# A change to a kernel

A Trainium2 kernel in raw Bass. Each change is traced through the code before it is run; then its result is given, and at the end why.

## The inputs

From the reference program:

~~~python
kernel_name = 'mk_prb_d1_jaxref_r8_92d24f'
~~~

The reference program's inputs, by name, type and shape:

~~~text
L0_attn_x: float32 [2, 1024, 128]
L0_attn_in_proj_w: float32 [4, 384, 128]
L0_attn_in_proj_b: float32 [4, 384]
L0_attn_out_proj_w: float32 [4, 128, 128]
L0_attn_out_proj_b: float32 [4, 128]
L0_attn_ffn1_w: float32 [4, 512, 128]
L0_attn_ffn1_b: float32 [4, 512]
L0_attn_ffn2_w: float32 [4, 128, 512]
L0_attn_ffn2_b: float32 [4, 128]
L0_attn_ln1_w: float32 [4, 128]
L0_attn_ln1_b: float32 [4, 128]
L0_attn_ln2_w: float32 [4, 128]
L0_attn_ln2_b: float32 [4, 128]
L0_attn_final_w: float32 [128]
L0_attn_final_b: float32 [128]
L0_ffn_router_w: float32 [128, 8]
L0_ffn_router_b: float32 [8]
L0_ffn_w1: float32 [8, 128, 512]
L0_ffn_b1: float32 [8, 512]
L0_ffn_w2: float32 [8, 512, 128]
L0_ffn_b2: float32 [8, 128]
~~~

## The kernel

This version passes the check below. Parts that the changes do not touch are left out, as marked.

~~~python
from contextlib import ExitStack
import concourse.bass as bass
from concourse import mybir
F32 = mybir.dt.float32
BF16 = mybir.dt.bfloat16
U32 = mybir.dt.uint32
ALU = mybir.AluOpType
ACT = mybir.ActivationFunctionType
AXX = mybir.AxisListType.X
ds = bass.ds
B, T, D, L, H, F, E = 2, 1024, 128, 4, 16, 512, 8
P = 128
HD = D // H
NT = B * T // P
TB = T // P
G = 4
UN = B * H // G
FT = F // P
ROWS = 64
EPS = 1e-5
QSCALE = float(HD) ** -0.5
Q_PARTS = ((slice(0, 3),), (slice(3, 5),), (slice(5, 6),))
K_PARTS = ((slice(0, 1), slice(4, 6)), (slice(1, 4, 2),), (slice(2, 3),))
P1_CHUNKS = [(i, h, c, 512 * c, min(512, P * (i + 1) - 512 * c))
             for i in range(TB) for c in range(1 + i // 4) for h in range(G)]
P1N = len(P1_CHUNKS)
P1L = G * TB // 2
P2_JOBS = [(qh, kt, max(512 * qh, P * kt), 512 * (qh + 1) - max(512 * qh, P * kt))
           for qh, tiles in ((0, (0, 1, 2, 3)), (1, (4, 5, 6, 7, 0, 1, 2, 3))) for kt in tiles]
JOBN = len(P2_JOBS)
DIAG = [kt >= 4 * qh for qh, kt, _, _ in P2_JOBS]
SLOTS = 2 * JOBN
PH = UN // B
CHUNKS = (("E", 0), ("X", 0), ("X", 1), ("E", 1), ("E", 2), ("E", 3))
HBUF = (0, 1, 0, 1, 0, 1)
GELUS = ((0, 10), (0, 22), (1, 7), (2, 10), (2, 17), (3, 10))
H_AT = (((0, 4), (0, 6), (0, 8), (0, 10)), ((0, 18), (0, 19), (0, 20), (0, 21)), ((1, 4), (1, 5), (1, 6), (1, 7)),
        ((2, 4), (2, 6), (2, 8), (2, 10)), ((2, 11), (2, 12), (2, 14), (2, 16)), ((3, 4), (3, 6), (3, 8), (3, 10)))
Y_AT = (((0, 23), (0, 23), (1, 0), (1, 0)), ((1, 8), (1, 8), (1, 9), (1, 9)), ((1, 11), (1, 12), (1, 13), (1, 14)),
        ((2, 18), (2, 18), (2, 19), (2, 19)), ((3, 11), (3, 11), (3, 12), (3, 12)), ((3, 15), (3, 16), (3, 17), (3, 18)))
ON_SCALAR = [(k, f) for k in (0, 3, 5) for f in range(FT)] + [(4, 2), (4, 3)]
RECIP = (0, 5)
NORM = ((0, 9), (0, 10))
STATS2, STATS1 = ((0, 13), (0, 16)), ((1, 10), (1, 15))
FINAL = ((3, 1), (3, 3))
HI, MID = ((1, 19), (1, 23)), ((1, 22), (2, 5))
# ... lines 47 to 58 left out
FIRST_PLAN, PLAN, LAST_PLAN = plan(False, True), plan(True, True), plan(True, False, turns=3, chunks=5)
START = [((), k, c) for k, c in (("ln1", 0), ("ln1", 1), ("q", 0), ("k", 0), ("q", 1), ("k", 1), ("v", 0), ("v", 1),
                                 ("turn0", 0))]
START_BANK = (7, 5, 7, 5, 7, 5, 7, 5, 7)
START_AFTER = (0, 0, 2, 2, 3, 4, 5, 6, 8)
END = [((), k, c) for k, c in
       [("h", (5, f)) for f in range(FT)] + [("y", 5), ("wo", 0), ("wo", 1), ("ln2", 0), ("ln2", 1)]
       + [("h", (k, f)) for k in (1, 2) for f in range(FT)] + [("y", 1), ("y", 2)]]
END_BANK = (0, 1, 2, 3, 7, 6, 5, 4, 3) + tuple(range(8)) + (0, 1)
END_AFTER = (0,) * 4 + (4,) * 3 + (7, 7) + (9,) * 8 + (17, 17)
def number(contents, kind, which):
    return [e[1:] for e in contents].index((kind, which))
def before(p):
    return len(START) + len(FIRST_PLAN) - len(PLAN) + len(PLAN) * p
def gelus_before(p):
    return UN // B - len(CHUNKS) + len(CHUNKS) * p
def build(nc, x, cA, rA, cB, moe, router_w, rb_b2, fin, ident, identb, iota, mask, m2, kcon, qcon, out):
    with ExitStack() as ctx:
        def sb(name, shape, dt=F32):
            return ctx.enter_context(nc.sbuf_tensor(name, shape, dt))
        def sem(name):
            return ctx.enter_context(nc.semaphore(name))
        def dram(name, shape, dt=F32):
            return nc.dram_tensor(name, shape, dt, kind="Internal").ap()
        PS = ctx.enter_context(nc.psum_tensor("PS", [P, 8, 512], F32))
        kst = dram("kst", [B, H, ROWS, T], BF16)
        qst = dram("qst", [B, H, ROWS, T], BF16)
        onum = dram("onum", [UN, G * HD, T])
        oden = dram("oden", [UN * G, T])
        orec = dram("orec", [UN * G, T])
        idf = sb("idf", [P, P])
        idb = sb("idb", [P, P], BF16)
        io8 = sb("io8", [P, E])
        mkw = sb("mkw", [P, 512])
        mk2 = sb("mk2", [P, 2, P], BF16)
        mhalf = sb("mhalf", [P, 4])
        rw = sb("rw", [P, E])
        rb = sb("rb", [P, E])
        b2e = sb("b2e", [E, D])
        finw = sb("finw", [P, 2, D])
        wA = sb("wA", [P, 3 * D + 4])
        wV = sb("wV", [P, D])
        wR = sb("wR", [P, 2, D])
        wB = sb("wB", [P, D + 2])
        NW = 2 * F + FT
        wE = [sb(f"wE{i}", [P, NW]) for i in range(3)]
        xin = sb("xin", [P, NT, D])
# ... lines 106 to 126 left out
        OT = x32[:, :, 0, :]
# ... lines 128 to 131 left out
        Kop = sb("Kop", [P, 4, 2, T], BF16)
        Qop = sb("Qop", [P, 2, 2, T], BF16)
        mx = sb("mx", [P, 2, TB, G, 2])
        negm = sb("negm", [P, 2, TB, G])
        mres = sb("mres", [P, 2, TB, G])
        mp = sb("mp", [P, 2, TB, G, 3], BF16)
        mrow = sb("mrow", [G * 3, 2, T], BF16)
        PR = sb("PR", [P, 4, 2, 512])
        osb = sb("osb", [P, 2, 512])
        den = sb("den", [P, 2, P])
        hb = sb("hb", [P, 2, FT, 512])
        names = """c_const c_x c_wA c_wB c_con c_out
            s_lnst s_lnag s_lnve s_lnrs s_lnxc s_lnT s_lnev
            s_ms s_lgp s_lg s_v8 s_i8 s_gd s_ge s_g s_gate s_gTp s_gT s_a0p s_a0
            s_hi s_r s_mid s_lo s_bias s_full s_taken s_gelu
            s_p1 s_p1m s_negm s_mpool s_vb
            s_s2 s_exp s_pv s_oev s_rc s_onT s_fin""".split()
        S = {n: sem(n) for n in names}
        c_wE = [sem(f"c_wE{i}") for i in range(2)]
        c_ldl = [sem(f"c_ldl{i}") for i in range(2)]
        c_ldr = [sem(f"c_ldr{i}") for i in range(2)]
        c_m = [[sem(f"c_m{i}{half}") for half in range(2)] for i in range(2)]
        c_o = [sem(f"c_o{i}") for i in range(2)]
        c_od = [sem(f"c_od{i}") for i in range(2)]
        c_stg = [[sem(f"c_stg{b}{half}") for half in range(2)] for b in range(B)]
        passed = sem("passed")
        c_den = [sem(f"c_den{b}") for b in range(B)]
        c_rec = [sem(f"c_rec{b}") for b in range(B)]
        c_OT = [sem(f"c_OT{b}") for b in range(B)]
        ODMA = 16 * 4
        STG = 16 * 7
        CR_EXP, CR_PV, CR_OEV = 2, 2, 1
        block = ctx.enter_context(nc.Block())
        kcov = kcon.bitcast(BF16)
        qcov = qcon.bitcast(BF16)
        xv = x.rearrange("b (t p) d -> p (b t) d", p=P)
        ov = out.rearrange("b (t p) d -> p (b t) d", p=P)
# ... lines 169 to 172 left out
        MISC = PS[:, 7, :]
        TURN = MISC.bitcast(BF16)[0:3 * G, 0:512]
        x0 = xn0T[:, :, :].rearrange("p b t -> p (b t)")
        def wait_apart(eng, semaphore, value):
            eng.wait_ge(semaphore, value)
            eng.sem_inc(passed, 1)
        def half_tiles(row, c):
            return slice(TB * row + 4 * c, TB * row + 4 * c + 4)
        @block.sync
        def _(sp):
            for h in range(2):
                sp.dma_start(xin[:, TB * h:TB * h + TB, :], xv[:, TB * h:TB * h + TB, :]).then_inc(S["c_x"], 16)
            for dst, src in ((idf[:, :], ident), (idb[:, :], identb.bitcast(BF16)), (io8[:, :], iota), (mkw[:, :], mask),
                             (mk2[:, :, :], m2.bitcast(BF16)),
                             (rw[:, :], router_w),
                             (rb[:, :], rb_b2[0:1, 0:E].to_broadcast([P, E])),
                             (b2e[:, :], rb_b2[1:1 + E, :]),
                             (finw[:, :, :], fin.unsqueeze(0).to_broadcast([P, 2, D]))):
                sp.dma_start(dst, src).then_inc(S["c_const"], 16)
            def weights_A(q):
                sp.dma_start(wA[:, :], cA[ds(q, 1), :, :].rearrange("l p n -> (l p) n")).then_inc(S["c_wA"], 16)
                sp.dma_start(wV[:, :], rA[ds(q, 1), 0, :].to_broadcast([P, D])).then_inc(S["c_wA"], 16)
                sp.dma_start(wR[:, 0, :], rA[ds(q, 1), 1, :].to_broadcast([P, D])).then_inc(S["c_wA"], 16)
            def weights_B(f):
                sp.dma_start(wB[:, :], cB[ds(f, 1), :, NW:].rearrange("l p n -> (l p) n")).then_inc(S["c_wB"], 16)
                sp.dma_start(wE[2][:, :], cB[ds(f, 1), :, 0:NW].rearrange("l p n -> (l p) n")).then_inc(S["c_wB"], 16)
                sp.dma_start(wR[:, 1, :], rA[ds(f, 1), 2, :].to_broadcast([P, D])).then_inc(S["c_wB"], 16)
            def expert(e, par):
                sp.dma_start(wE[par][:, :], moe[ds(e, 1), :, :].rearrange("l p n -> (l p) n")).then_inc(c_wE[par], 16)
            weights_A(0)
            expert(0, 0)
# ... lines 204 to 207 left out
            def load(u, par, kb, half):
                c = (c_ldl, c_ldr)[half][par]
                cols = slice(512 * half, 512 * half + 512)
                sp.dma_start(Qop[:, par, :, cols], qun[u, :, :, cols]).then_inc(c, 16)
                sp.dma_start(Kop[:, kb, :, cols], kun[u, :, :, cols]).then_inc(c, 16)
            def staging(m, row, c, parts_of):
                cols = slice(512 * c, 512 * c + 512)
                for part in parts_of:
                    wait_apart(sp, S[("s_hi", "s_mid", "s_lo")[part]], m + 1)
                    for s, dst in ((0, qfill), (1, kfill)):
                        for blocks in (Q_PARTS, K_PARTS)[s][part]:
                            n = len(range(8)[blocks])
                            sp.dma_start(dst[row, :, blocks, cols],
                                         parts[:, part, s, cols].unsqueeze(1).to_broadcast([P, n, 512]))\
                                .then_inc(c_stg[row][c], 16)
            def minus_max(n, par, half):
                wait_apart(sp, S["s_taken"], n + 1)
                cols = slice(512 * half, 512 * half + 512)
                for h in range(G):
                    r = ROWS * (h % 2) + 8 * 3 + 7
                    sp.dma_start(Qop[r:r + 17:8, par, h // 2, cols], mrow[3 * h:3 * h + 3, par, cols])\
                        .then_inc(c_m[par][half], 16)
            def outputs(u, U, qh):
                wait_apart(sp, S["s_oev"], 2 * U + qh + 1 + CR_OEV)
                cols = slice(512 * qh, 512 * qh + 512)
                sp.dma_start(oden[G * u:G * u + G, cols], osb[HD:P:32, qh, :]).then_inc(c_od[qh], 16)
                for h in range(G):
                    sp.dma_start(onum[u, HD * h:HD * h + HD, cols], osb[32 * h:32 * h + HD, qh, :])\
                        .then_inc(c_o[qh], 16)
# ... lines 237 to 245 left out
            def reciprocals_out(p, row):
                wait_apart(sp, S["s_rc"], p)
                sp.dma_start(orec[half_heads(row), :].rearrange("h (c n) -> (h c) n", n=P), den[:, row, :])\
                    .then_inc(c_rec[row], 16)
            def reciprocals_in(f, row):
                wait_apart(sp, c_rec[row], 16 * f + 16)
                sp.dma_start(rT[:, row, :], orec[half_heads(row), :].unsqueeze(1).to_broadcast([H, HD, T]))\
                    .then_inc(c_OT[row], 16)
            def half_heads(row):
                return slice(H * row, H * row + H)
            def phase(p, b, f, q, base, contents):
                row = 1 - b
                if f is not None:
                    sums_in(p, f, row)
                for j in range(PH):
                    U, u, par = PH * p + j, PH * b + j, j % 2
                    minus_max(base + number(contents, "turn%d" % j, 1), par, 1)
                    if j == 0 and f is not None:
                        reciprocals_out(p, row)
                        if b == 1:
                            wait_apart(sp, S["s_taken"], base)
                            wait_apart(sp, S["s_bias"], 4 * p)
                            weights_B(f)
                        reciprocals_in(f, row)
                    if j == 2 and q is not None:
                        staging(2 * p + 2, row, 0, (0, 1, 2))
                        staging(2 * p + 3, row, 1, (0, 1, 2))
                    outputs(u, U, 0)
                    if j == 0 and q is not None:
                        wait_apart(sp, S["s_taken"], base)
                        expert(p + 1, row)
                        if b == 1:
                            weights_A(q)
                    if j < 3 or q is not None:
                        minus_max(base + number(contents, "turn%d" % j, 0), 1 - par, 0)
                    if j < 2 or q is not None:
                        for half in range(2):
                            wait_apart(sp, S["s_s2"], 24 * U + (8, 24)[half])
                            if j == 2:
                                wait_apart(sp, c_stg[row][half], STG * (q + 1))
                            load((u + 2) % UN, par, (j + 2) % 4, half)
                    outputs(u, U, 1)
# ... lines 288 to 308 left out
        def _(pool):
            pool.memset(mhalf[:, :], -0.5).then_inc(S["s_ms"], 1)
            pool.memset(vbuf[:, :, :, :, :], 1.0).then_inc(S["s_ms"], 1)
            pool.memset(mx[:, :, :, :, :], -3.0e38).then_inc(S["s_ms"], 1)
            pool.wait_ge(S["s_ms"], 3)
            def rstd_of(idx, c):
                pool.wait_ge(S["s_lnve"], idx + 1)
                pool.tensor_tensor(rstd[:, c, :], ve[:, c, :], mhalf[:, :], ALU.pow).then_inc(S["s_lnrs"], 1)
            def split_mid(m, row, c):
                cols = slice(512 * c, 512 * c + 512)
                pool.wait_ge(S["s_hi"], m + 1)
                pool.tensor_tensor(x32[:, row, :, cols], x32[:, row, :, cols], parts[:, 0, :, cols],
                                   ALU.subtract).then_inc(S["s_r"], 1)
            def split_lo(m, row, c):
                cols = slice(512 * c, 512 * c + 512)
                pool.wait_ge(S["s_mid"], m + 1)
                pool.tensor_tensor(parts[:, 2, :, cols], x32[:, row, :, cols], parts[:, 1, :, cols],
                                   ALU.subtract).then_inc(S["s_lo"], 1)
            def add_bias(which, idx, row, c):
                pool.wait_ge(S["s_lnxc"], idx + 1)
                tiles = xr[:, half_tiles(row, c), :]
                pool.tensor_tensor(tiles, tiles, wR[:, which:which + 1, :].to_broadcast([P, 4, D]), ALU.add)\
                    .then_inc(S["s_bias"], 1)
            def values(u, par):
                pool.tensor_copy(vbuf[:, par, :, :, 0:HD],
                                 vsb[:, u, :, :].rearrange("p k (g e) -> p k g e", g=G)).then_inc(S["s_vb"], 1)
            def max_parts(U, par, half):
                n = 2 * U + half
                tiles = slice(4 * half, 4 * half + 4)
                wait_apart(pool, S["s_negm"], n + 1)
                pool.tensor_copy(mp[:, par, tiles, :, 0], negm[:, par, tiles, :]).then_inc(S["s_mpool"], 1)
                pool.wait_ge(S["s_mpool"], 4 * n + 1)
                pool.tensor_tensor(mres[:, par, tiles, :], negm[:, par, tiles, :], mp[:, par, tiles, :, 0],
                                   ALU.subtract).then_inc(S["s_mpool"], 1)
                wait_apart(pool, S["s_mpool"], 4 * n + 2)
                pool.tensor_copy(mp[:, par, tiles, :, 1], mres[:, par, tiles, :]).then_inc(S["s_mpool"], 1)
                pool.wait_ge(S["s_mpool"], 4 * n + 3)
                pool.tensor_tensor(mp[:, par, tiles, :, 2], mres[:, par, tiles, :], mp[:, par, tiles, :, 1],
                                   ALU.subtract).then_inc(S["s_mpool"], 1)
            def phase(p, b, f, q, base, contents):
                row = 1 - b
                for j in range(PH):
                    U, par = PH * p + j, j % 2
                    max_parts(U, par, 1)
                    if j == 2 and q is not None:
                        split_lo(2 * p + 2, row, 0)
                        split_mid(2 * p + 3, row, 1)
                    if j < 3 or q is not None:
                        if j == 3:
                            wait_apart(pool, S["s_taken"], base + number(contents, "v", 1) + 1)
                        wait_apart(pool, S["s_pv"], 12 * U + CR_PV)
                        values((PH * b + j + 1) % UN, 1 - par)
                    if j == 2 and q is not None:
                        split_lo(2 * p + 3, row, 1)
                    if j < 3 or q is not None:
                        max_parts(U + 1, 1 - par, 0)
                    if j == 0 and f is not None:
                        for c in range(2):
                            rstd_of(4 * p + 4 + c, c)
                        wait_apart(pool, S["c_wB"], 48 * (f + 1))
                        for c in range(2):
                            add_bias(1, 4 * p + 4 + c, row, c)
                    if j == 1:
                        for c in range(2):
                            rstd_of(4 * p + 6 + c, c)
                            if q is not None:
                                if c == 0:
                                    wait_apart(pool, S["c_wA"], 48 * (q + 1))
                                add_bias(0, 4 * p + 6 + c, row, c)
                        if q is not None:
                            split_mid(2 * p + 2, row, 0)
            for i in range(4):
                rstd_of(i, i % 2)
            split_mid(0, 0, 0)
            split_lo(0, 0, 0)
            for i in range(4, 6):
                rstd_of(i, i % 2)
            split_mid(1, 0, 1)
            split_lo(1, 0, 1)
            pool.wait_ge(S["s_taken"], number(START, "v", 1) + 1)
            values(0, 0)
            pool.wait_ge(S["c_wA"], 48)
            pool.wait_ge(S["s_lnT"], 4)
            for c in range(2):
                add_bias(0, 2 + c, 0, c)
            max_parts(0, 0, 0)
            phase(0, 0, None, 0, len(START), FIRST_PLAN)
            with pool.Fori(0, L - 1, 1) as l:
                phase(2 * l + 1, 1, l, l + 1, before(2 * l + 1), PLAN)
                phase(2 * l + 2, 0, l, l + 1, before(2 * l + 2), PLAN)
            phase(7, 1, L - 1, None, before(7), LAST_PLAN)
            for c in range(2):
                rstd_of(36 + c, c)
            for c in range(2):
                add_bias(1, 36 + c, 1, c)
            for c in range(2):
                rstd_of(38 + c, c)
        @block.scalar
        def _(act):
            act.sem_inc(S["s_exp"], CR_EXP)
            act.sem_inc(S["s_oev"], CR_OEV)
            def norm_out(n, which, layer, row, c, bank=7):
                w, at, loaded = ((wA, 3 * D, S["c_wA"]), (wB, D, S["c_wB"]))[which - 1]
                wait_apart(act, loaded, 48 * (layer + 1))
                act.wait_ge(S["s_full"], n + 1)
                act.activation(xnT[:, row, 512 * c:512 * c + 512], PS[:, bank, :], ACT.Identity, scale=w[:, at:at + 1],
                               bias=w[:, at + 1:at + 2]).then_inc(S["s_taken"], 1)
            def x0_out(k):
                act.wait_ge(S["s_lnT"], k + 1)
                act.activation(x0[:, 512 * k:512 * k + 512], PS[:, k, :], ACT.Copy).then_inc(S["s_lnev"], 1)
            def turn_out(n, U, par, half):
                act.wait_ge(S["s_full"], n + 1)
                act.activation(mrow[:, par, 512 * half:512 * half + 512], TURN, ACT.Copy).then_inc(S["s_taken"], 1)
            def h_out(n, k, f, b):
                act.wait_ge(S["s_full"], n + 1)
                w = wE[b if CHUNKS[k][0] == "E" else 2]
                act.activation(hb[:, HBUF[k], f, :], MISC, ACT.Identity, bias=w[:, 2 * F + f:2 * F + f + 1])\
                    .then_inc(S["s_taken"], 1)
            def gelu(chunk, taken):
                act.wait_ge(S["s_taken"], taken)
                act.activation(hb[:, HBUF[chunk], :, :], hb[:, HBUF[chunk], :, :], ACT.Gelu).then_inc(S["s_gelu"], 1)
            def split_hi(m, row, c, taken):
                cols = slice(512 * c, 512 * c + 512)
                act.wait_ge(S["s_taken"], taken)
                act.activation(parts[:, 0, :, cols], x32[:, row, :, cols], ACT.Copy).then_inc(S["s_hi"], 1)
            def split_mid(m, row, c):
                cols = slice(512 * c, 512 * c + 512)
                act.wait_ge(S["s_r"], m + 1)
                act.activation(parts[:, 1, :, cols], x32[:, row, :, cols], ACT.Copy).then_inc(S["s_mid"], 1)
            def exps(U, c):
                t, a = c // 2, c % 2
                n = P2_JOBS[t][3]
                act.wait_ge(S["s_s2"], 24 * U + c + 1)
                if a == 0:
                    act.wait_ge(S["s_pv"], 12 * U + t - 1 + CR_PV)
                act.activation(PR[:, c % 4, :, 0:n], PS[:, 2 * (c % 2):2 * (c % 2) + 2, 0:n], ACT.Exp)\
                    .then_inc(S["s_exp"], 1)
            def sums_out(U, qh):
                act.wait_ge(S["s_pv"], 12 * U + (4, 12)[qh] + CR_PV)
                act.wait_ge(c_od[qh], 16 * U + 16)
                act.wait_ge(c_o[qh], ODMA * U + ODMA)
                act.activation(osb[:, qh, :], PS[:, 4, :], ACT.Copy).then_inc(S["s_oev"], 1)
            def phase(p, b, f, q, base, contents):
                row = 1 - b
                for j in range(PH):
                    U, par = PH * p + j, j % 2
                    for s in range(SLOTS):
                        exps(U, s)
                        if s == 0 and not (f is None and j == 0):
                            sums_out(U - 1, 1)
                        if s == 9:
                            sums_out(U, 0)
                        for n, (spots, kind, which) in enumerate(contents):
                            if (j, s) in spots:
                                if kind[:4] == "turn" and which == 1:
                                    turn_out(base + n, U, par, 1)
                                if kind[:4] == "turn" and which == 0:
                                    turn_out(base + n, U + 1, 1 - par, 0)
                                if kind == "h" and which in ON_SCALAR:
                                    h_out(base + n, which[0], which[1], b)
                                if kind == "ln2":
                                    norm_out(base + n, 2, f, row, which)
                                if kind == "ln1":
                                    norm_out(base + n, 1, q, row, which)
                        for k in range(6):
                            if GELUS[k] == (j, s) and ("y", k) in [e[1:] for e in contents]:
                                gelu(k, base + number(contents, "h", (k, 3)) + 1)
                        for c in range(2):
                            if q is not None and HI[c] == (j, s):
                                split_hi(2 * p + 2 + c, row, c, base + number(contents, "k", c) + 1)
                            if q is not None and MID[c] == (j, s):
                                split_mid(2 * p + 2 + c, row, c)
# ... lines 481 to 493 left out
            act.wait_ge(S["s_gTp"], 1)
            act.activation(gT[:, :], PS[0:E, 0:4, :], ACT.Copy).then_inc(S["s_gT"], 1)
            turn_out(number(START, "turn0", 0), 0, 0, 0)
            phase(0, 0, None, 0, len(START), FIRST_PLAN)
# ... lines 498 to 510 left out
        def _(pe):
            pe.sem_inc(S["s_pv"], CR_PV)
            def taken(n):
                if not (isinstance(n, int) and n == 0):
                    pe.wait_ge(S["s_taken"], n)
            def turn(n, U, par, half):
                pe.wait_ge(S["s_mpool"], 4 * (2 * U + half) + 4)
                taken(n)
                for i in range(4):
                    last = pe.transpose(TURN[:, P * i:P * i + P],
                                        mp[:, par, 4 * half + i, :, :].rearrange("p g c -> p (g c)"), idb[:, :])
                last.then_inc(S["s_full"], 1)
            def norm_turn(n, idx, row, c, bank=7):
                pe.wait_ge(S["s_lnxc"], idx + 1)
                taken(n)
                for t in range(4):
                    last = pe.transpose(PS[:, bank, P * t:P * t + P], xc[:, TB * row + 4 * c + t, :], idf[:, :])
                last.then_inc(S["s_full"], 1)
            def h_piece(n, k, i, f, b, row, bank=7):
# ... lines 530 to 537 left out
                taken(n)
                pe.matmul(PS[:, bank, :], w[:, P * f:P * f + P], src, start=True, stop=True).then_inc(S["s_full"], 1)
            def y_piece(n, k, g, b, j, bank=7):
                w = wE[b if CHUNKS[k][0] == "E" else 2]
# ... lines 542 to 549 left out
            def attention_out(n, m, f, row, c, bank=7):
# ... lines 551 to 553 left out
                for t in range(4):
                    last = pe.matmul(PS[:, bank, P * t:P * t + P], OT[:, row, P * (4 * c + t):P * (4 * c + t) + P],
                                     wB[:, 0:D], start=True, stop=True)
                last.then_inc(S["s_full"], 1)
            def project(n, s, q, row, c, bank=7):
                if s == 0:
                    wait_apart(pe, S["c_wA"], 48 * (q + 1))
                taken(n)
                if s < 2:
                    last = pe.matmul(PS[:, bank, :], wA[:, D * s:D * s + D], xnT[:, row, 512 * c:512 * c + 512],
                                     start=True, stop=True)
                else:
                    for t in range(4):
                        last = pe.matmul(PS[:, bank, P * t:P * t + P], xnT[:, row, P * (4 * c + t):P * (4 * c + t) + P],
                                         wA[:, 2 * D:3 * D], start=True, stop=True)
                last.then_inc(S["s_full"], 1)
            def p1_chunk(U, par, kb, nth, k, first=False):
                i, h, c, k0, n = P1_CHUNKS[k]
                if k == 0:
                    pe.wait_ge(c_ldl[par], 32 * (nth + 1))
                if k == P1L:
                    pe.wait_ge(c_ldr[par], 32 * (nth + 1))
                if k >= 2 or not first:
                    pe.wait_ge(S["s_p1m"], P1N * U + k - 1)
                r = slice(ROWS * (h % 2), ROWS * (h % 2) + ROWS)
                pe.matmul(PS[:, 5 + k % 2, 0:n], Qop[r, par, h // 2, P * i:P * i + P],
                          Kop[r, kb, h // 2, k0:k0 + n], start=True, stop=True).then_inc(S["s_p1"], 1)
            def p2_pair(U, par, kb, nth, c):
                t, a = c // 2, c % 2
                qh, kt, q0, n = P2_JOBS[t]
                if c == 0 or c == 8:
                    pe.wait_ge(c_m[par][c // 8], 64 * (nth + 1))
                pe.wait_ge(S["s_exp"], 24 * U + c - 1 + CR_EXP)
                for j in range(2):
                    r = slice(ROWS * j, ROWS * j + ROWS)
                    last = pe.matmul(PS[:, 2 * (c % 2) + j, 0:n], Kop[r, kb, a, P * kt:P * kt + P],
                                     Qop[r, par, a, q0:q0 + n], start=True, stop=not DIAG[t])
                if DIAG[t]:
                    for side in range(2):
                        for j in range(2):
                            r = slice(ROWS * j, ROWS * j + ROWS)
                            last = pe.matmul(PS[:, 2 * (c % 2) + j, ROWS * side:ROWS * side + ROWS], mk2[r, side, :],
                                             idb[r, r], start=False, stop=side == 1)
                last.then_inc(S["s_s2"], 1)
            def p2_values(U, par, t):
                qh, kt, q0, n = P2_JOBS[t]
                if t == 0:
                    pe.wait_ge(S["s_vb"], U + 1)
                if t in (0, 4):
                    pe.wait_ge(S["s_oev"], 2 * U + qh + CR_OEV)
                pe.wait_ge(S["s_exp"], 24 * U + 2 * t + 2 + CR_EXP)
                for h in range(G):
                    last = pe.matmul(PS[32 * h:32 * h + 32, 4, q0 - 512 * qh:512], vbuf[:, par, kt, h, :],
                                     PR[:, 2 * (t % 2) + h // 2, h % 2, 0:n],
                                     start=t in (0, 4), stop=t in (3, 11))
                last.then_inc(S["s_pv"], 1)
            def phase(p, b, f, q, base, contents):
                row = 1 - b
                place = f if b == 1 else q
                g0 = 0 if f is None else gelus_before(p)
                done = [k for k in range(6) if CHUNKS[k][0] == "E" or f is not None]
                for j in range(PH):
                    U, par, nth = PH * p + j, j % 2, 2 * p + j // 2
                    more = j < 3 or q is not None
                    for s in range(SLOTS):
                        if more:
                            p1_chunk(U + 1, 1 - par, (j + 1) % 4, nth + par, 2 * s)
                        p2_pair(U, par, j, nth, s)
                        for n, (spots, kind, which) in enumerate(contents):
                            if (j, s) in spots:
                                if kind[:4] == "turn" and which == 1:
                                    turn(base + n, U, par, 1)
                                if kind[:4] == "turn" and which == 0:
                                    turn(base + n, U + 1, 1 - par, 0)
                                if kind == "h":
                                    h_piece(base + n, which[0], place if CHUNKS[which[0]][0] == "E" else f,
                                            which[1], b, row)
                                if kind == "wo":
                                    attention_out(base + n, 2 * p - 2 + which, f, row, which)
                                if kind == "ln2":
                                    norm_turn(base + n, 4 * p + 4 + which, row, which)
                                if kind == "ln1":
                                    norm_turn(base + n, 4 * p + 6 + which, row, which)
                                if kind in ("q", "k", "v"):
                                    project(base + n, "qkv".index(kind), q, row, which)
                                if kind == "y":
                                    for t in range(4):
                                        if spots[t] == (j, s):
                                            y_piece(base + n, which, g0 + done.index(which), b, t)
                        if more:
                            p1_chunk(U + 1, 1 - par, (j + 1) % 4, nth + par, 2 * s + 1)
                        if s == 0 and not (f is None and j == 0):
                            p2_values(U - 1, 1 - par, JOBN - 1)
                        if s % 2 == 1 and s >= 3:
                            p2_values(U, par, s // 2 - 1)
            pe.wait_ge(S["c_const"], 16 * 9)
            for n, (_, kind, c) in enumerate(START):
                if kind == "ln1":
                    norm_turn(START_AFTER[n], 2 + c, 0, c, START_BANK[n])
                if kind in ("q", "k", "v"):
                    project(START_AFTER[n], "qkv".index(kind), 0, 0, c, START_BANK[n])
            for k in range(4):
                pe.wait_ge(S["s_lnxc"], (1, 2, 5, 6)[k])
                for t in range(4):
                    last = pe.transpose(PS[:, k, P * t:P * t + P], xr[:, 4 * k + t, :], idf[:, :])
                last.then_inc(S["s_lnT"], 1)
            pe.wait_ge(S["s_lnev"], 4)
            for t in range(NT):
                last = pe.matmul(PS[:, 4, E * t:E * t + E], x0[:, P * t:P * t + P], rw[:, :], start=True, stop=True)
            last.then_inc(S["s_lgp"], 1)
            pe.wait_ge(S["s_taken"], 8)
            for k in range(P1N):
                p1_chunk(0, 0, 0, 0, k, first=True)
                if k == 8:
                    pe.wait_ge(S["s_gate"], 1)
                    for t in range(NT):
                        last = pe.transpose(PS[0:E, t // 4, P * (t % 4):P * (t % 4) + P], gate[:, t, :], idf[:, :])
                    last.then_inc(S["s_gTp"], 1)
                if k == 20:
                    turn(number(START, "turn0", 0), 0, 0, 0)
                if k == 24:
                    pe.wait_ge(S["s_gT"], 1)
                if k >= 24 and k % 6 == 0:
                    j = (k - 24) // 6
                    for t in range(4 * j, 4 * j + 4):
                        last = pe.matmul(PS[:, j, P * (t % 4):P * (t % 4) + P], gT[:, P * t:P * t + P], b2e[:, :],
                                         start=True, stop=True)
                    last.then_inc(S["s_a0p"], 1)
            pe.wait_ge(S["s_a0"], 4)
# ... lines 683 to 689 left out
            for n, (_, kind, which) in enumerate(END):
                after, bank = base + END_AFTER[n], END_BANK[n]
                if n == 0:
                    pe.wait_ge(S["s_oev"], 2 * L * UN + CR_OEV)
                    pe.wait_ge(S["s_p1m"], L * UN * P1N)
                if kind == "wo":
                    attention_out(after, 14 + which, L - 1, 1, which, bank)
# ... lines 697 to 704 left out
        def _(dve):
# ... lines 706 to 708 left out
            def ln_sums(idx, row, c, src):
                for t in range(4):
                    last = dve.bn_stats(st[:, c, t, :], src[:, TB * row + 4 * c + t, :])
                last.then_inc(S["s_lnst"], 1)
            def ln_mean(idx, c):
                wait_apart(dve, S["s_lnst"], idx + 1)
                for t in range(4):
                    last = dve.bn_aggr(mv[:, c, t, :], st[:, c, t, :])
                last.then_inc(S["s_lnag"], 1)
            def ln_var(idx, c):
                dve.wait_ge(S["s_lnag"], idx + 1)
                dve.tensor_scalar(ve[:, c, :], mv[:, c, :, 1], EPS, None, ALU.add).then_inc(S["s_lnve"], 1)
            def ln_stats(idx, row, c, src):
                ln_sums(idx, row, c, src)
                ln_mean(idx, c)
                ln_var(idx, c)
            def ln_apply(idx, row, c, src, dst, tiles=(0, 1, 2, 3)):
                if tiles[0] == 0:
                    dve.wait_ge(S["s_lnrs"], idx + 1)
                for t in tiles:
                    tile = TB * row + 4 * c + t
                    last = dve.tensor_scalar(dst[:, tile, :], src[:, tile, :], mv[:, c, t, 0:1],
                                             rstd[:, c, t:t + 1], ALU.subtract, ALU.mult)
                if tiles[-1] == 3:
                    last.then_inc(S["s_lnxc"], 1)
            def h_out(n, k, f, b, bank):
                dve.wait_ge(S["s_full"], n + 1)
                w = wE[b if CHUNKS[k][0] == "E" else 2]
                dve.tensor_scalar(hb[:, HBUF[k], f, :], PS[:, bank, :], w[:, 2 * F + f:2 * F + f + 1], None, ALU.add)\
                    .then_inc(S["s_taken"], 1)
# ... lines 739 to 753 left out
            def wo_out(n, biases, row, c, bank):
                wait_apart(dve, S["s_bias"], biases)
                dve.wait_ge(S["s_full"], n + 1)
                tiles = xr[:, half_tiles(row, c), :]
                dve.tensor_tensor(tiles, PS[:, bank, :].rearrange("p (t d) -> p t d", t=4), tiles, ALU.add)\
                    .then_inc(S["s_taken"], 1)
            def qk_out(n, s, row, c, bank):
                dve.wait_ge(S["s_full"], n + 1)
                dve.tensor_scalar(x32[:, row, s, 512 * c:512 * c + 512], PS[:, bank, :], wA[:, 3 * D + 2 + s:3 * D + 3 + s],
                                  QSCALE if s == 0 else 1.0, ALU.add, ALU.mult).then_inc(S["s_taken"], 1)
            def v_out(n, row, c, bank):
                dve.wait_ge(S["s_full"], n + 1)
                dve.tensor_tensor(vsb[:, 4 * row:4 * row + 4, 4 * c:4 * c + 4, :].rearrange("p g k e -> p k g e"),
                                  PS[:, bank, :].rearrange("p (k g e) -> p k g e", k=4, g=4),
                                  wV[:, :].rearrange("p (o g e) -> p o g e", o=1, g=4).to_broadcast([P, 4, 4, G * HD]),
                                  ALU.add).then_inc(S["s_taken"], 1)
# ... lines 770 to 780 left out
            def reciprocals(f, row):
                dve.wait_ge(c_den[row], 16 * f + 16)
                dve.reciprocal(den[:, row, :], den[:, row, :]).then_inc(S["s_rc"], 1)
            def normalise(f, row, c):
                cols = slice(512 * c, 512 * c + 512)
                dve.wait_ge(c_OT[row], 32 * f + 32)
                dve.tensor_tensor(OT[:, row, cols], OT[:, row, cols], rT[:, row, cols], ALU.mult)\
                    .then_inc(S["s_onT"], 1)
# ... lines 789 to 797 left out
            def maximum(U, par, k):
                i, h, c, k0, n = P1_CHUNKS[k]
                chunk = PS[:, 5 + k % 2, 0:n]
                if k0 + n == P * (i + 1):
                    wait_apart(dve, S["s_p1"], P1N * U + k + 1)
                    dve.tensor_tensor_reduce(chunk, chunk, mkw[:, 512 - n:512], 1.0, -3.0e38, ALU.add, ALU.max,
                                             mx[:, par, i, h, c:c + 1]).then_inc(S["s_p1m"], 1)
                else:
                    dve.wait_ge(S["s_p1"], P1N * U + k + 1)
                    dve.tensor_reduce(mx[:, par, i, h, c:c + 1], chunk, AXX, ALU.max).then_inc(S["s_p1m"], 1)
                if k == P1L - 1 or k == P1N - 1:
                    tiles = slice(0, 4) if k == P1L - 1 else slice(4, 8)
                    dve.wait_ge(S["s_p1m"], P1N * U + k + 1)
                    dve.tensor_reduce(negm[:, par, tiles, :], mx[:, par, tiles, :, :], AXX, ALU.max, negate=True)\
                        .then_inc(S["s_negm"], 1)
            def ln_step(idx, row, c, first, now, ready):
                (j, k), (j0, s0) = now, first
# ... lines 815 to 826 left out
            def phase(p, b, f, q, base, contents):
                row = 1 - b
                for j in range(PH):
                    U, par = PH * p + j, j % 2
                    for k in range(P1N):
                        if j < 3 or q is not None:
                            maximum(U + 1, 1 - par, k)
                        now = (j, k // 2)
                        if k % 2 == 0:
                            for n, (spots, kind, which) in enumerate(contents):
                                if spots[-1] == now and not (kind == "h" and which in ON_SCALAR):
                                    out_of_bank(base + n, kind, which, p, 4 * p, b, row)
                        for c in range(2):
                            if f is not None:
                                ln_step(4 * p + 4 + c, row, c, STATS2[c], (j, k), base + number(contents, "wo", c) + 1)
                            ln_step(4 * p + 6 + c, row, c, STATS1[c], (j, k),
                                    None if f is None else base + number(contents, "y", 1 + c) + 1)
                        if k % 2 == 0:
                            continue
                        if f is not None and now == RECIP:
                            reciprocals(f, row)
                        for c in range(2):
                            if f is not None and now == NORM[c]:
                                normalise(f, row, c)
                            if q is None and now == FINAL[c]:
                                final(row, c, 4 * p + 6 + c)
            dve.wait_ge(S["c_x"], 16 * 2)
# ... lines 854 to 856 left out
                ln_apply(c, 0, c, xin, xr)
            for c in range(2):
                dve.wait_ge(S["s_lnxc"], c + 1)
                ln_stats(2 + c, 0, c, xr)
            for c in range(2):
                ln_apply(2 + c, 0, c, xr, xc)
            for n, (_, kind, c) in enumerate(START):
                out_of_bank(n, kind, c, 0, 0, 0, 0, START_BANK[n])
            for c in range(2):
                ln_stats(4 + c, 1, c, xin)
            for c in range(2):
                ln_apply(4 + c, 1, c, xin, xr)
            dve.wait_ge(S["c_const"], 16 * 9)
            dve.wait_ge(S["s_lgp"], 1)
            dve.tensor_tensor(lg[:, :, :], PS[:, 4, 0:NT * E].rearrange("p (t e) -> p t e", e=E),
                              rb[:, :].unsqueeze(1).to_broadcast([P, NT, E]), ALU.add).then_inc(S["s_lg"], 1)
            dve.wait_ge(S["s_lg"], 1)
            for t in range(NT):
                last = dve.max(v8[:, t, :], lg[:, t, :])
            last.then_inc(S["s_v8"], 1)
            dve.wait_ge(S["s_v8"], 1)
            dve.tensor_tensor(gd[:, :], v8[:, :, 1], v8[:, :, 0], ALU.subtract).then_inc(S["s_gd"], 1)
            for t in range(NT):
                last = dve.max_index(i8[:, t, :], v8[:, t, :], lg[:, t, :])
            last.then_inc(S["s_i8"], 1)
# ... lines 882 to 900 left out
            for k in range(P1N):
                maximum(0, 0, k)
                if k >= 26 and k % 6 == 2:
                    j = (k - 26) // 6
                    dve.wait_ge(S["s_a0p"], j + 1)
# ... lines 906 to 932 left out
def bf16_bits(a):
    import numpy as np
    w = np.ascontiguousarray(a, np.float32).view(np.uint32).astype(np.uint64)
    return ((w + 0x7FFF + ((w >> 16) & 1)) >> 16).astype(np.uint16)
def bf16_parts(a, n=3):
    import numpy as np
    out = []
    r = np.asarray(a, np.float64)
    for _ in range(n):
        bits = bf16_bits(r)
        out.append(bits)
        r = r - (bits.astype(np.uint32) << 16).view(np.float32).astype(np.float64)
    return out
def constants():
    import numpy as np
    one = bf16_bits(1.0)
    pos = np.arange(P)
    mask = np.zeros((P, 512), np.float32)
    mask[:, 512 - P:] = np.where(pos[None, :] > pos[:, None], -1.0e30, 0.0)
    m2 = np.where(pos[None, None, :] > (pos % ROWS)[:, None, None] + ROWS * np.arange(2)[None, :, None], -1.0e30, 0.0)
    kcon = np.zeros((H, 8, 2, T), np.uint16)
    qcon = np.zeros((H, 8, 2, T), np.uint16)
    slopes = (2.0 ** (-0.5 * np.arange(1, H + 1))).astype(np.float32)
    for h in range(H):
        pos = slopes[h].astype(np.float64) * np.arange(T)
        for i, part in enumerate(bf16_parts(pos)):
            kcon[h, i, 0] = part
        for i, part in enumerate(bf16_parts(-pos)):
            qcon[h, i, 1] = part
        qcon[h, 0:3, 0] = one
        kcon[h, 0:3, 1] = one
        kcon[h, 3:6, 1] = one
    return dict(ident=np.eye(P, dtype=np.float32), identb=bf16_bits(np.eye(P)),
                iota=np.tile(np.arange(E, dtype=np.float32), (P, 1)),
                mask=mask, m2=bf16_bits(m2),
                kcon=kcon.reshape(H * 8, 2, T), qcon=qcon.reshape(H * 8, 2, T))
def kernel(**inputs):
    import numpy as _np
    import concourse.bacc as _bacc
    from concourse import mybir as _mybir
    from concourse.bass_utils import run_bass_kernel_spmd as _run
    a = {k.replace("L0_attn_", "a_").replace("L0_ffn_", "m_"): _np.asarray(v) for k, v in inputs.items()}
    cat = _np.concatenate
    def col(v):
        return v[..., None]
    def tiles(w):
        n = w.shape[0]
        return w.reshape(n, FT, P, D).transpose(0, 2, 1, 3).reshape(n, P, FT * D)
    bi = a["a_in_proj_b"]
    layout = dict(
        x=a["a_x"],
        cA=cat([a["a_in_proj_w"].transpose(0, 2, 1), col(a["a_ln1_w"]), col(a["a_ln1_b"]),
                col(bi[:, 0:D]), col(bi[:, D:2 * D])], axis=2),
        rA=_np.stack([bi[:, 2 * D:], a["a_out_proj_b"], a["a_ffn2_b"]], axis=1),
        cB=cat([a["a_ffn1_w"].transpose(0, 2, 1), tiles(a["a_ffn2_w"].transpose(0, 2, 1)),
                a["a_ffn1_b"].reshape(L, FT, P).transpose(0, 2, 1),
                a["a_out_proj_w"].transpose(0, 2, 1), col(a["a_ln2_w"]), col(a["a_ln2_b"])], axis=2),
        moe=cat([a["m_w1"], tiles(a["m_w2"]), a["m_b1"].reshape(E, FT, P).transpose(0, 2, 1)], axis=2),
        router_w=a["m_router_w"],
        rb_b2=cat([_np.pad(a["m_router_b"], (0, D - E))[None], a["m_b2"]], axis=0),
        fin=_np.stack([a["a_final_w"], a["a_final_b"]]),
    )
    layout.update(constants())
    nc = _bacc.Bacc("TRN2", target_bir_lowering=False, num_devices=1)
    arrays, args = {}, {}
    for name, v in layout.items():
        v = _np.ascontiguousarray(v)
        arrays[f"in_{name}"] = v
        args[name] = nc.dram_tensor(f"in_{name}", v.shape, _mybir.dt.from_np(v.dtype), kind="ExternalInput").ap()
    args["out"] = nc.dram_tensor("out_0", (B, T, D), _mybir.dt.float32, kind="ExternalOutput").ap()
    build(nc, **args)
    r = _run(nc, [arrays], core_ids=[0])
    return r.results[0]["out_0"]
~~~

## The check

Each version is built for the chip and then run in the instruction-level simulator with its race detector on. The run must end, and the outputs must be finite and agree with the reference within bounds. A version can fail by a data race, a semaphore race, a deadlock, NaN or inf, wrong values, a read of memory that it has not written, or a refusal by the build. The simulator fills memory that was never written with NaN and refuses most reads of bytes that still belong to an earlier tile. The race detector takes semaphore waits and drains, with what follows from them, as order. Queue order serves between TensorE's matmuls and transposes, except in the row-tile case below; on another engine it does not order a compute instruction's write after an earlier compute instruction's read, whatever the distance. It also counts as data races, when nothing orders them, two engines on one PSUM bank and 32-partition quadrant, reads included; two matmuls from different row tiles of one tiling mode into one bank and quadrant; and two Pool instructions in which different Q7 cores both read or both write the same 16 partitions, the cores being counted from each operand's start partition. A wait on an engine's compute instruction covers its earlier compute instructions. Most reads of SBUF or PSUM bytes last written under another tensor's name are refused, padding included.

## Change 1, to the kernel above

~~~diff
--- before.py
+++ after.py
@@ -90,7 +90,7 @@
         idb = sb("idb", [P, P], BF16)
         io8 = sb("io8", [P, E])
         mkw = sb("mkw", [P, 512])
-        mk2 = sb("mk2", [P, 2, P], BF16)
+        mk2 = sb("mk2", [P, P], BF16)
         mhalf = sb("mhalf", [P, 4])
         rw = sb("rw", [P, E])
         rb = sb("rb", [P, E])
@@ -183,7 +183,7 @@
             for h in range(2):
                 sp.dma_start(xin[:, TB * h:TB * h + TB, :], xv[:, TB * h:TB * h + TB, :]).then_inc(S["c_x"], 16)
             for dst, src in ((idf[:, :], ident), (idb[:, :], identb.bitcast(BF16)), (io8[:, :], iota), (mkw[:, :], mask),
-                             (mk2[:, :, :], m2.bitcast(BF16)),
+                             (mk2[:, :], m2.bitcast(BF16)),
                              (rw[:, :], router_w),
                              (rb[:, :], rb_b2[0:1, 0:E].to_broadcast([P, E])),
                              (b2e[:, :], rb_b2[1:1 + E, :]),
@@ -589,11 +589,8 @@
                     last = pe.matmul(PS[:, 2 * (c % 2) + j, 0:n], Kop[r, kb, a, P * kt:P * kt + P],
                                      Qop[r, par, a, q0:q0 + n], start=True, stop=not DIAG[t])
                 if DIAG[t]:
-                    for side in range(2):
-                        for j in range(2):
-                            r = slice(ROWS * j, ROWS * j + ROWS)
-                            last = pe.matmul(PS[:, 2 * (c % 2) + j, ROWS * side:ROWS * side + ROWS], mk2[r, side, :],
-                                             idb[r, r], start=False, stop=side == 1)
+                    for j in range(2):
+                        last = pe.matmul(PS[:, 2 * (c % 2) + j, 0:P], mk2[:, :], idb[:, :], start=False, stop=True)
                 last.then_inc(S["s_s2"], 1)
             def p2_values(U, par, t):
                 qh, kt, q0, n = P2_JOBS[t]
@@ -949,7 +946,7 @@
     pos = np.arange(P)
     mask = np.zeros((P, 512), np.float32)
     mask[:, 512 - P:] = np.where(pos[None, :] > pos[:, None], -1.0e30, 0.0)
-    m2 = np.where(pos[None, None, :] > (pos % ROWS)[:, None, None] + ROWS * np.arange(2)[None, :, None], -1.0e30, 0.0)
+    m2 = np.where(pos[None, :] > pos[:, None], -1.0e30, 0.0)
     kcon = np.zeros((H, 8, 2, T), np.uint16)
     qcon = np.zeros((H, 8, 2, T), np.uint16)
     slopes = (2.0 ** (-0.5 * np.arange(1, H + 1))).astype(np.float32)
~~~

### Trace

1. The diff, hunk by hunk.
   - `mk2` goes from `[P, 2, P]` to `[P, P]` BF16: 512 to 256 bytes per partition.
   - The sync constant DMA names `mk2[:, :]`. Source, semaphore `c_const` and list position stay.
   - In `p2_pair`, the four mask matmuls of a diagonal job (two sides, two row halves, 64 columns each) become two, one per `j`, with K = 128, 128 columns, banks `2 * (c % 2) + j`, `start=False, stop=True`. The last one still carries `s_s2`.
   - In `constants()`, `m2` goes from `[128, 2, 128]` to `[128, 128]`.

2. Space and constant load. SBUF use falls by 256 bytes per partition, so no space sum is needed. `bf16_bits(m2)` gives uint16 `[128, 128]`, and `m2.bitcast(BF16)` keeps that shape because the element size is equal. The destination is 128 partitions by 128 elements, so shapes agree. The tuple of constants still has nine entries: idf, idb, io8, mkw, mk2, rw, rb, b2e, finw. `pe.wait_ge(S["c_const"], 16 * 9)` stands before any START work on TensorE and needs all nine DMAs complete, since no other printed increment feeds that semaphore. Thus every byte of `mk2` and `idb` has landed, under its own name, before the first mask matmul.

3. Host-side value of `m2`. Is `pos` still the plain position vector? `pos = np.arange(P)` is set above, and the loop that rebinds `pos` to slopes comes after `m2`. Hence `m2[a, b] = -1e30` where b > a, else 0.

4. Orientation of the product. The Trainium skill's TensorE page states that a matmul computes `lhsT.T @ rhs`. Here `lhsT = mk2` and `rhs = idb`, the identity, so out[m, n] = mk2[n, m], which is -1e30 where m > n. In the score matmul the stationary operand is `Kop[..., P * kt:P * kt + P]` and the moving one is `Qop[..., q0:q0 + n]`, so m counts keys and n counts queries. For a diagonal job q0 = 128·kt, so output column 0 is query 128·kt and row 0 is key 128·kt. A key later than the query is masked, as causal attention needs.
   - Sample m = 100, n = 70. Old: side 1, k = 6 in each half, 100 > 6 + 64, masked. New: 100 > 70, masked.
   - Sample m = 64, n = 64. Old: 64 > 0 + 64 false. New: 64 > 64 false.
   - Sample m = 10, n = 100. Both give 0.

5. Is the mask added twice now that K is 128 rather than 64? In the old form each bank got one 64-row product per side: for j = 0 rows 0-63 of `mk2`, for j = 1 rows 64-127, whose contents repeat through `pos % ROWS`. Each column got its mask once. In the new form column n meets only row k = n of the identity, again once per bank. Other terms are a finite number times 0, so no NaN arises. The masked score stays about -1e30, and `ACT.Exp` takes it to 0 as before.

6. Column range and bits. `P2_JOBS` gives the diagonal jobs t = 0..3 with (q0, n) = (0,512), (128,384), (256,256), (384,128), and t = 4..7 with (512,512), (640,384), (768,256), (896,128). Jobs 8..11 have kt 0..3 with qh 1, so `DIAG` is false. The smallest n is 128, so columns 0:128 always lie inside 0:n. The score matmul has `start=True` and sets the bits for columns 0:n on all four quadrants because M = 128. The mask matmul with `start=False` therefore adds. No `start=True` into the same bank stands between: the j = 1 score goes to the neighbouring bank. The 128-column output is 512 bytes, within one bank. The PSUM page says `last_mm` has no effect, and the group is closed once in any case.

7. Row tiles. Does the full-height mask matmul conflict with the score matmul just in front on the same bank? Take c = 0: score j = 0 uses rows 0-63 into bank 0, score j = 1 uses rows 64-127 into bank 1; then mask j = 0 uses rows 0-127 into bank 0, mask j = 1 the same into bank 1. No wait lies between.
   The hazard on the PSUM page is two writes "from different row tiles of one tiling mode" into one bank and quadrant. The 64-row score tile and the 128-row mask tile belong to different modes, and the full-height one covers the rows of either score tile, so they are not two separate row tiles that run side by side. The two masks share one tile, and so are in order even apart from their different banks. The check likewise limits its conflict to one tiling mode and otherwise lets queue order serve. That closes the question by the stated rule, though j = 1 (start row 64, then start row 0) leaves some doubt if the detector compared only start rows.

8. The same place with other neighbours. `p1_chunk` is a 64-row matmul into bank 5 + k % 2, `p2_values` is K = 128 into bank 4, and `turn` writes bank 7. None shares banks 0-3 with the masks. The next 64-row write to the same bank is `p2_pair(c + 2)`, behind `s_exp >= 24 * U + c + 1 + CR_EXP`, which counts `exps(U, c)` as finished. That activation itself waited on `s_s2` from the last mask matmul. So full-height mask then 64-row score on one bank is ordered by semaphores.

9. Completion signal. `last` after the loop is the j = 1 mask. Does one increment also cover mask j = 0? The TensorE page states that matmuls complete in program order, and the check counts a wait on a compute instruction as covering earlier compute instructions on that engine. `exps` reads banks `2*(c%2)` and the next one after `s_s2 >= 24 * U + c + 1`. One increment per pair remains, 24 per unit, so every threshold stands. For c = 16 onward no mask is issued and `last` is the j = 1 score, as before.

10. Operand legality. Stationary `[128, 128]` BF16 and moving `[128, 128]` BF16 both start at partition 0 in SBUF; output is fp32 in PSUM from partition 0. The sliced `idb[r, r]` disappears, and `idb[:, :]` is already the transpose identity in `turn`. `mkw`, used by `maximum`, is untouched, so the maxima agree with the same causal pattern.

11. Weighing. Values, bits, shapes, load order and semaphore counts all close. The riskiest new access is the K = 128 mask into bank `2 * (c % 2) + 1` right behind the score from rows 64-127. The mode difference in the stated conflict rule and TensorE queue order close it. The forecast is that the version passes, with a data race on that pair as the remaining doubt.

Verdict before the run: it passes the check (chance of passing: 86 in 100).

### Result

The version passed the check. It also gave the right result on a Trainium2 chip.

## Why change 1 passed

A near version produced NaN or inf:

~~~text
NonfiniteError: dt.float32@PS_set:[[4096, 128], [1, 1024]]_acted has 18 nonfinite elements, 0.01373291015625%
~~~

From that version to this one (the hunks that bear on the fault; 10 others are left out):

~~~diff
--- before.py
+++ after.py
@@ -345,9 +346,4 @@
                 pool.tensor_tensor(mp[:, par, tiles, :, 2], mres[:, par, tiles, :], mp[:, par, tiles, :, 1],
                                    ALU.subtract).then_inc(S["s_mpool"], 1)
-            def cut(U, t):
-                wait_apart(pool, S["s_exp"], 24 * U + 2 * t + 2 + CR_EXP)
-                blocks = PR[:, 2 * (t % 2):2 * (t % 2) + 2, :, 0:P]
-                pool.affine_select(out=blocks, in_=blocks, pattern=[[0, 2], [0, 2], [1, P]], compare_op=ALU.is_ge,
-                                   fill=0.0, base=0, channel_multiplier=-1).then_inc(S["s_cut"], 1)
             def phase(p, b, f, q, base, contents):
                 row = 1 - b
@@ -604,5 +588,8 @@
                     r = slice(ROWS * j, ROWS * j + ROWS)
                     last = pe.matmul(PS[:, 2 * (c % 2) + j, 0:n], Kop[r, kb, a, P * kt:P * kt + P],
-                                     Qop[r, par, a, q0:q0 + n], start=True, stop=True)
+                                     Qop[r, par, a, q0:q0 + n], start=True, stop=not DIAG[t])
+                if DIAG[t]:
+                    for j in range(2):
+                        last = pe.matmul(PS[:, 2 * (c % 2) + j, 0:P], mk2[:, :], idb[:, :], start=False, stop=True)
                 last.then_inc(S["s_s2"], 1)
             def p2_values(U, par, t):
@@ -612,6 +599,4 @@
                 if t in (0, 4):
                     pe.wait_ge(S["s_oev"], 2 * U + qh + CR_OEV)
-                if DIAG[t]:
-                    pe.wait_ge(S["s_cut"], 8 * U + CUTS[t])
                 pe.wait_ge(S["s_exp"], 24 * U + 2 * t + 2 + CR_EXP)
                 for h in range(G):
@@ -962,4 +947,5 @@
     mask = np.zeros((P, 512), np.float32)
     mask[:, 512 - P:] = np.where(pos[None, :] > pos[:, None], -1.0e30, 0.0)
+    m2 = np.where(pos[None, :] > pos[:, None], -1.0e30, 0.0)
     kcon = np.zeros((H, 8, 2, T), np.uint16)
     qcon = np.zeros((H, 8, 2, T), np.uint16)
~~~

The easiest place to break was the causal cut before the exponential. `exps` applies `ACT.Exp` to every score in columns `0:n`, later keys included, while `maximum` adds `mkw` first, so the subtracted maximum covers allowed keys only. A later key's score may lie far above it. The line that keeps this right is `pe.matmul(PS[:, 2 * (c % 2) + j, 0:P], mk2[:, :], idb[:, :], start=False, stop=True)`. It adds `mk2.T`, which is -1e30 where key > query, once per bank, before `s_s2` releases `exps`.

The near version had no such matmul. Its `cut` zeroed the blocks of `PR` with `affine_select` only after waiting on `s_exp`. The message names the activated value of a PS read of 128 by 1024, and 18 of 131072 elements is 0.01373291015625%. That fits two 512-column banks, likely a diagonal job with n = 512, whose `Exp` overflowed before `cut` could act. The stop on a nonfinite activation result comes from the message. The message does not name the unit or job. On a chip the later fill with 0.0 might have hidden those values; not run.

The full-height form is sound: `start=False` adds where the score matmul set the bits (PSUM page), and 0:P lies within every diagonal n, 128 at least.

The trace in hindsight. The forecast was right. Steps 4 and 5 decided it: the orientation, the mask counted once per bank, and the masked score taken to 0 by `ACT.Exp`. Step 6 secured accumulation. Recounted: `p2_pair(c + 2)` waits for 24U + c + 3, which equals 24U + c + 1 + CR_EXP; diagonal n runs 512, 384, 256, 128 twice; nine constants are loaded. The pass and the right result on the chip settle the doubt in step 7 about a 128-row mask behind a 64-row score in one bank. Steps 4 and 5 did not state that an unmasked score could overflow `Exp`, the danger the near run shows. No step rested on left-out lines.

To carry over. When a causal mask in an attention kernel is reshaped or moved, check that it reaches the scores before the exponential whenever the subtracted maximum ignores masked keys, and check its orientation and that each column receives it once.
